# A change to a kernel

A Trainium2 kernel in raw Bass. Each change is traced through the code before it is run; then its result is given, and at the end why.

## The inputs

From the reference program:

~~~python
kernel_name = 'mk_cond_resid_d2_seqx_r2_b13ec0'
~~~

The reference program's inputs, by name, type and shape:

~~~text
x: float32 [8, 1024, 512]
cond_512: float32 [8, 256]
L0_cond_weight: float32 [512, 512]
L0_cond_bias: float32 [512]
L0_cond_affine_w: float32 [512, 256]
L0_cond_affine_b: float32 [512]
L1_cond_k_aff_w: float32 [512, 256]
L1_cond_k_aff_b: float32 [512]
L1_cond_k_w: float32 [512, 512]
L1_cond_k_b: float32 [512]
L1_cond_o_aff_w: float32 [512, 256]
L1_cond_o_aff_b: float32 [512]
L1_cond_o_w: float32 [512, 512]
L1_cond_o_b: float32 [512]
~~~

## The kernel

This version passes the check below. Lines that stand in the diff are not repeated here, as marked.

~~~python
from contextlib import ExitStack
import concourse.bass as bass
from concourse import mybir
F32 = mybir.dt.float32
F32R = mybir.dt.float32r
ALU = mybir.AluOpType
ACT = mybir.ActivationFunctionType
AX_X = mybir.AxisListType.X
P = 128
HEADS = 16
EPS = 1e-8
CLAMP = 256.0
DMA = 16
def build(nc, xT, condT, wT, affT, aff_b, lin_b, block_ones, token_mask, head_diag, dim_eye, outT):
    F, NT = xT.shape
    SD, B = condT.shape
    HD = F // HEADS
    KB = F // P
    SB = SD // P
    HR = P // HD
    T = 256
    N = NT // T
    PER_BATCH = NT // B // T
    TB = T // HR
    TG = P // HEADS
    NG = T // TG
    GJ = NG // HR
    NC = HEADS + HD
    SU = NG // GJ
# ... lines 30 to 35 stand in the diff
    L0, K, O = range(3)
    assert HR == 4 and TG == 8 and GJ * NC <= 512 and NG * HEADS == 512 and W == 2 * GJ
    xT_v = xT.rearrange("(k p) t -> p k t", p=P)
    outT_v = outT.rearrange("(k p) t -> p k t", p=P)
    with ExitStack() as ctx:
        def sb(name, shape, dt=F32):
            return ctx.enter_context(nc.sbuf_tensor(name, [P] + shape, dt))
        def ps(name, shape):
            return ctx.enter_context(nc.psum_tensor(name, [P] + shape, F32))
        def sem(name):
            return ctx.enter_context(nc.semaphore(name))
        w_hi = [sb(f"w_hi{l}", [KB, F], F32R) for l in range(3)]
        w_lo = [sb(f"w_lo{l}", [KB, F], F32R) for l in range(3)]
        style = [sb(f"style{l}", [KB, B]) for l in range(3)]
        style_sq = [sb(f"style_sq{l}", [KB, B]) for l in range(3)]
        demod = [sb(f"demod{l}", [KB, B]) for l in range(3)]
        norm = [sb(f"norm{l}", [KB, B]) for l in range(3)]
        affb_sb = [sb(f"affb{l}", [KB]) for l in range(3)]
        bias_sb = [sb(f"bias{l}", [KB]) for l in range(3)]
        cond_sb = sb("cond", [SB, B])
        ones_f = sb("ones_f", [P])
        ones_r = sb("ones_r", [P], F32R)
        tok_mask = sb("tok_mask", [TG])
# ... lines 59 to 68 stand in the diff
        mx = sb("mx", [NG])
        mx_hi, mx_lo = sb("mx_hi", [NG], F32R), sb("mx_lo", [NG], F32R)
        md_hi, md_lo = sb("md_hi", [NG, HEADS], F32R), sb("md_lo", [NG, HEADS], F32R)
        ex = sb("ex", [NG, HEADS])
        ex_hi, ex_lo = sb("ex_hi", [NG, HEADS], F32R), sb("ex_lo", [NG, HEADS], F32R)
        rcp = sb("rcp", [NG, HEADS])
        err = sb("err", [NG, HEADS])
        prob = sb("prob", [NG, HEADS])
# ... lines 77 to 103 stand in the diff
        a_xhi, v_xlo = sem("a_xhi"), sem("v_xlo")
        v_clip, v_x1 = sem("v_clip"), sem("v_x1")
        a_x1hi, v_x1lo = sem("a_x1hi"), sem("v_x1lo")
        a_krhs = sem("a_krhs")
        pe_s, a_sv = sem("pe_s"), sem("a_sv")
        v_max, v_mhi, v_mlo, v_diag = sem("v_max"), sem("v_mhi"), sem("v_mlo"), sem("v_diag")
        pe_c, v_sub, a_exp = sem("pe_c"), sem("v_sub"), sem("a_exp")
        v_ehi, v_elo, pe_d = sem("v_ehi"), sem("v_elo"), sem("pe_d")
        a_ln, a_rcp, v_err, v_rcp = sem("a_ln"), sem("a_rcp"), sem("v_err"), sem("v_rcp")
        v_prob, v_pbd = sem("v_prob"), sem("v_pbd")
        pe_pv, a_y, v_yr = sem("pe_pv"), sem("a_y"), sem("v_yr")
        a_yhi, v_ylo = sem("a_yhi"), sem("v_ylo")
        v_out = sem("v_out")
        def pe_steps(i):
            def blocks(l, c):
                return [("lin", l, c, m) for m in range(KB)] if 0 <= c < N else []
# ... lines 120 to 129 stand in the diff
                    block_no[step[1:]] = len(block_no)
        def done(l, c, m):
            return block_no[(l, c, m)] + 1
        block = ctx.enter_context(nc.Block())
        @block.sync
        def _(sp):
            def load_x(c):
# ... lines 137 to 154 stand in the diff
                c = i - 1
                if 0 <= c < N:
                    if c == 0:
                        sp.wait_ge(g_zero, 1)
# ... lines 159 to 168 stand in the diff
            for b in range(2):
# ... lines 170 to 215 stand in the diff
                pe.wait_ge(ld_kbd, DMA * HR * (c + 1))
                if c == 0:
                    pe.wait_ge(v_eye, 1)
                for j in range(SU):
                    if SU * c + j >= 2:
                        pe.wait_ge(a_sv, SU * c + j - 1)
                    for q in range(GJ):
                        for u in range(2):
                            g = j * W + 2 * q + u
                            mm = pe.matmul(s_ps[64 * u:64 * u + 64, j % 2, q * NC:(q + 1) * NC],
                                           k_bd[:, :, g], k_rhs[:, :, g], start=True, stop=True)
                    mm.then_inc(pe_s, 1)
            def over_token(c, ready, hi, lo, raised):
                pe.wait_ge(ready, c + 1)
                for r in (hi, lo):
                    mm = pe.matmul(cd_ps[:, :], ones_r[:, :], r[:, :, :].rearrange("p g h -> p (g h)"),
                                   start=(r is hi), stop=(r is lo))
                mm.then_inc(raised, 1)
            def pv(c):
                pe.wait_ge(v_pbd, c + 1)
                if c == 0:
                    pe.wait_ge(v_norm, 3)
                for q in range(GJ):
                    if q % PB == 0 and c:
                        pe.wait_ge(a_y, NPB * (c - 1) + q // PB + 1)
                    for j in range(HR):
                        grp = j * GJ + q
                        mm = pe.matmul(y_ps[HD * j:HD * (j + 1), q // PB, (q % PB) * P:(q % PB + 1) * P],
                                       sv_sb[:, c % 2, grp, HEADS:NC],
# ... lines 245 to 257 stand in the diff
                    elif step[0] == "scores":
                        scores(step[1])
                    elif step[0] == "max":
                        if step[1] == 0:
                            pe.wait_ge(a_ones, 1)
                        else:
                            pe.wait_ge(v_err, step[1])
                        over_token(step[1], v_diag, md_hi, md_lo, pe_c)
                    else:
                        over_token(step[1], v_elo, ex_hi, ex_lo, pe_d)
        @block.scalar
        def _(act):
            def evacuate(l, c, m, out):
                act.wait_ge(pe_lin, done(l, c, m))
                b = c // PER_BATCH
                src = lin_ps[:, block_no[(l, c, m)] % NLB, 0:T]
                if l == O:
# ... lines 275 to 317 stand in the diff
                act.wait_ge(a_ln, c + 1)
                act.activation(rcp[:], rcp[:], ACT.Exp, scale=-1.0).then_inc(a_rcp, 1)
            def x1_hi_of(c, h):
# ... lines 321 to 332 stand in the diff
                act.wait_ge(pe_s, SU * c + j + 1)
                act.activation(sv_sb[:, c % 2, j * GJ:(j + 1) * GJ, :],
                               s_ps[:, j % 2, 0:GJ * NC].rearrange("p (g n) -> p g n", n=NC),
                               ACT.Copy).then_inc(a_sv, 1)
            def evacuate_y(c, k):
                if c and k == 0:
                    act.wait_ge(v_yr, c)
                act.wait_ge(pe_pv, NPB * c + k + 1)
                act.activation(y_sb[:, :, :, k * 2 * PB:(k + 1) * 2 * PB].rearrange("p h b w -> p w b h"),
                               y_ps[:, k, :].rearrange("p (w b h) -> p w b h", b=HR, h=HEADS),
                               ACT.Copy).then_inc(a_y, 1)
            def exponentials(c):
# ... lines 345 to 416 stand in the diff
            def demod_of(l):
                dve.wait_ge(pe_norm, l + 1)
                dve.tensor_scalar(norm[l][:], y_ps[:, 1, l * KB * B:(l + 1) * KB * B]
# ... lines 420 to 440 stand in the diff
                        v = dve.tensor_copy(yr_sb[HD * hr:HD * (hr + 1), :, j * TB:(j + 1) * TB],
                                            y_v[HD * j:HD * (j + 1), hr::HR, :])
# ... lines 443 to 449 stand in the diff
                dve.tensor_tensor(x1h, x1h, x_sb[:, c % 2, h * half:(h + 1) * half], ALU.add).then_inc(v_x1, 1)
            def maxima(c):
                dve.wait_ge(a_sv, SU * (c + 1))
                dve.tensor_reduce(out=mx[:], in_=sv_sb[:, c % 2, :, 0:HEADS], axis=AX_X,
                                  op=ALU.max).then_inc(v_max, 1)
                dve.wait_ge(v_max, c + 1)
                dve.tensor_copy(mx_hi[:], mx[:]).then_inc(v_mhi, 1)
                dve.wait_ge(v_mhi, c + 1)
                dve.tensor_tensor(mx_lo[:], mx[:], mx_hi[:], ALU.subtract).then_inc(v_mlo, 1)
                dve.wait_ge(v_mlo, c + 1)
                for src, dst in ((mx_hi, md_hi), (mx_lo, md_lo)):
                    v = dve.tensor_tensor(dst[:], src[:].unsqueeze(2).to_broadcast([P, NG, HEADS]),
                                          diag[:].unsqueeze(1).to_broadcast([P, NG, HEADS]), ALU.mult)
                v.then_inc(v_diag, 1)
# ... lines 464 to 470 stand in the diff
                dve.tensor_tensor(err[:], rcp[:], cd_ps[:, :].rearrange("p (g h) -> p g h", h=HEADS),
                                  ALU.mult).then_inc(v_err, 1)
                dve.wait_ge(v_err, c + 1)
                dve.scalar_tensor_tensor(out=rcp[:], in0=err[:], scalar=2.0, in1=rcp[:],
                                         op0=ALU.subtract, op1=ALU.mult).then_inc(v_rcp, 1)
                dve.wait_ge(v_rcp, c + 1)
                dve.scalar_tensor_tensor(out=prob[:], in0=rcp[:], scalar=-1.0, in1=ex[:],
                                         op0=ALU.mult, op1=ALU.mult).then_inc(v_prob, 1)
            def spread_probabilities(c):
                dve.wait_ge(v_prob, c + 1)
                dve.wait_ge(pe_pv, NPB * c)
                for t in range(TG):
                    v = dve.tensor_scalar(p_bd[:, :, t, :], prob[:], tok_mask[:, t:t + 1], None, ALU.mult)
                v.then_inc(v_pbd, 1)
            def subtract_maxima(c):
                dve.wait_ge(pe_c, c + 1)
                dve.tensor_tensor(ex[:], sv_sb[:, c % 2, :, 0:HEADS],
                                  cd_ps[:, :].rearrange("p (g h) -> p g h", h=HEADS),
                                  ALU.subtract).then_inc(v_sub, 1)
            def split_exponentials(c):
                dve.wait_ge(a_exp, c + 1)
# ... lines 492 to 537 stand in the diff
def kernel(**inputs):
    import numpy as np
    import concourse.bacc as bacc
    from concourse.bass_utils import run_bass_kernel_spmd
    x = np.asarray(inputs["x"])
    B, L, F = x.shape
    part = np.arange(P)
    cols = lambda v: np.ascontiguousarray(np.asarray(v).reshape(F // P, P).T)
    turned = lambda a: np.ascontiguousarray(np.asarray(a).T)
    arrays = {"xT": turned(x.reshape(B * L, F)), "condT": turned(inputs["cond_512"])}
    for l, (w, aw, ab, b) in enumerate(_LAYERS):
        arrays[f"wT{l}"], arrays[f"affT{l}"] = turned(inputs[w]), turned(inputs[aw])
        arrays[f"aff_b{l}"], arrays[f"lin_b{l}"] = cols(inputs[ab]), cols(inputs[b])
    HD = F // HEADS
    arrays["block_ones"] = (part[:, None] // HEADS == part[None, :] // HEADS).astype(np.float32)
    arrays["token_mask"] = (part[:, None] // HEADS == np.arange(P // HEADS)[None, :]).astype(np.float32)
    arrays["head_diag"] = (part[:, None] % HEADS == np.arange(HEADS)[None, :]).astype(np.float32)
    arrays["dim_eye"] = (part[:, None] % HD == np.arange(HD)[None, :]).astype(np.float32)
    nc = bacc.Bacc("TRN2", target_bir_lowering=False, num_devices=1)
    d = {n: nc.dram_tensor(n, a.shape, mybir.dt.from_np(a.dtype), kind="ExternalInput").ap() for n, a in arrays.items()}
    outT = nc.dram_tensor("outT", (F, B * L), F32, kind="ExternalOutput").ap()
    three = lambda n: [d[f"{n}{l}"] for l in range(3)]
    build(nc, d["xT"], d["condT"], three("wT"), three("affT"), three("aff_b"), three("lin_b"),
          d["block_ones"], d["token_mask"], d["head_diag"], d["dim_eye"], outT)
    r = run_bass_kernel_spmd(nc, [arrays], core_ids=[0])
    return np.ascontiguousarray(r.results[0]["outT"].T).reshape(B, L, F)
~~~

## The check

Each version is built for the chip and then run in the instruction-level simulator with its race detector on. The run must end, and the outputs must be finite and agree with the reference within bounds. A version can fail by a data race, a semaphore race, a deadlock, NaN or inf, wrong values, a read of memory that it has not written, or a refusal by the build. The simulator fills memory that was never written with NaN and refuses most reads of bytes that still belong to an earlier tile.

## Change 1, to the kernel above

~~~diff
--- before.py
+++ after.py
@@ -30,6 +30,8 @@
     PB = 512 // P
     NPB = GJ // PB
     W = TB // HR
+    DEPTH = 4
+    NX1 = DEPTH + 1
     NLB = 3
     GAIN = (float(SD) ** -0.5, 1.0, 1.0)
     SCALE = float(HD) ** -0.5
@@ -59,10 +61,10 @@
         diag = sb("diag", [HEADS])
         eye = sb("eye", [HD])
         x_sb = sb("x", [2, KB, T])
-        x1_sb = sb("x1", [4, KB, T])
+        x1_sb = sb("x1", [NX1, KB, T])
         x_hi, x_lo = sb("x_hi", [KB, T], F32R), sb("x_lo", [KB, T], F32R)
         x1_hi, x1_lo = sb("x1_hi", [KB, T], F32R), sb("x1_lo", [KB, T], F32R)
-        kx_sb = sb("kx", [KB, T])
+        kx_sb = sb("kx", [2, KB, T])
         k_rhs = sb("k_rhs", [NC, TB])
         k_bd = sb("k_bd", [HR * HEADS, TB])
         sv_sb = sb("sv", [2, NG, NC])
@@ -77,27 +79,29 @@
         p_bd = sb("p_bd", [NG, TG, HEADS])
         y_sb = sb("y", [HEADS, HR, W])
         yr_sb = sb("yr", [KB, T])
-        y_hi, y_lo = sb("y_hi", [KB, T], F32R), sb("y_lo", [KB, T], F32R)
+        y_hi, y_lo = sb("y_hi", [2, KB, T], F32R), sb("y_lo", [2, KB, T], F32R)
         o_sb = sb("o", [2, KB, T])
         aff_v = [k_rhs[:, :, :].rearrange("p a b -> p (a b)")[:, l * SB * F:(l + 1) * SB * F]
                  .rearrange("p (s f) -> p s f", s=SB) for l in range(3)]
         pbd_flat = p_bd[:, :, :, :].rearrange("p a b c -> p (a b c)")
-        w_raw = [pbd_flat[:, 0:KB * F], pbd_flat[:, KB * F:2 * KB * F], sb("w_raw2", [KB * F])[:, :]]
-        w_raw = [w.rearrange("p (k f) -> p k f", k=KB) for w in w_raw]
-        w_sq = sb("w_sq", [KB, F])
+        kbd_flat = k_bd[:, :, :].rearrange("p a b -> p (a b)")
+        x1_flat = x1_sb[:, 1:NX1].rearrange("p n k t -> p (n k t)")
+        *w_raw, w_sq0, w_sq1, w_sq2 = [v[:, h * KB * F:(h + 1) * KB * F].rearrange("p (k f) -> p k f", k=KB)
+                                       for v in (pbd_flat, kbd_flat, x1_flat) for h in range(2)]
+        w_sq = [w_sq0, w_sq1, w_sq2]
         lin_ps = ps("lin_ps", [NLB, 512])
         s_ps = ps("s_ps", [2, 512])
         cd_ps = ps("cd_ps", [512])
         y_ps = ps("y_ps", [NPB, 512])
         ld_const = [sem(f"ld_const{l}") for l in range(3)]
-        ld_small = sem("ld_small")
+        ld_first, ld_small = sem("ld_first"), sem("ld_small")
         ld_x = [sem(f"ld_x{i}") for i in range(2)]
         ld_kbd = sem("ld_kbd")
         st_o = [sem(f"st_o{i}") for i in range(2)]
         g_zero = sem("g_zero")
         v_eye = sem("v_eye")
         pe_style, v_style = sem("pe_style"), sem("v_style")
-        v_ssq, v_wsq = sem("v_ssq"), sem("v_wsq")
+        v_ssq, v_wsq, g_wsq = sem("v_ssq"), sem("v_wsq"), sem("g_wsq")
         pe_norm, v_norm, a_norm, v_demod = sem("pe_norm"), sem("v_norm"), sem("a_norm"), sem("v_demod")
         a_whi, v_wlo, a_ones = sem("a_whi"), sem("v_wlo"), sem("a_ones")
         pe_lin, a_lin = sem("pe_lin"), sem("a_lin")
@@ -120,10 +124,12 @@
             def one(step, c):
                 return [(step, c)] if 0 <= c < N else []
             l0, k, h = blocks(L0, i), blocks(K, i), KB // 2
-            return (l0 + [("setup", K)] * (i == 0) + one("sum", i - 2) + blocks(O, i - 3) + one("scores", i - 1)
-                    + k[:h] + one("pv", i - 2) + k[h:] + one("max", i - 1) + [("setup", O)] * (i == 0))
+            o = blocks(O, i - 4)
+            return (l0[:h] + one("max", i - 2) + l0[h:] + [("setup", K)] * (i == 0)
+                    + o[:1] + one("sum", i - 2) + o[1:] + k + [("setup", O)] * (i == 0)
+                    + one("scores", i - 1) + one("pv", i - 2))
         block_no = {}
-        ITER = N + 3
+        ITER = N + DEPTH
         for i in range(ITER):
             for step in pe_steps(i):
                 if step[0] == "lin":
@@ -137,18 +143,19 @@
                 if c >= 2:
                     sp.wait_ge(v_x1, 2 * (c - 1))
                 sp.dma_start(x_sb[:, c % 2], xT_v[:, :, c * T:(c + 1) * T]).then_inc(ld_x[c % 2], DMA)
-            sp.dma_start(cond_sb[:], condT.rearrange("(s p) b -> p s b", p=P)).then_inc(ld_small, DMA)
-            sp.dma_start(aff_v[0], affT[0].rearrange("(s p) f -> p s f", p=P)).then_inc(ld_small, DMA)
+            def load_affine(l, landed):
+                sp.dma_start(aff_v[l], affT[l].rearrange("(s p) f -> p s f", p=P)).then_inc(landed, DMA)
+                sp.dma_start(affb_sb[l][:], aff_b[l]).then_inc(landed, DMA)
+            sp.dma_start(cond_sb[:], condT.rearrange("(s p) b -> p s b", p=P)).then_inc(ld_first, DMA)
+            load_affine(L0, ld_first)
+            load_x(0)
+            for l in (K, O):
+                sp.dma_start(w_raw[l], wT[l].rearrange("(k p) f -> p k f", p=P)).then_inc(ld_const[l], DMA)
+                load_affine(l, ld_small)
+            for l in range(3):
+                sp.dma_start(bias_sb[l][:], lin_b[l]).then_inc(ld_small, DMA)
             for src, dst in [(block_ones, ones_f), (token_mask, tok_mask), (head_diag, diag), (dim_eye, eye)]:
                 sp.dma_start(dst[:], src).then_inc(ld_small, DMA)
-            for l in range(3):
-                sp.dma_start(affb_sb[l][:], aff_b[l]).then_inc(ld_small, DMA)
-                sp.dma_start(bias_sb[l][:], lin_b[l]).then_inc(ld_small, DMA)
-            for l in (1, 2):
-                sp.dma_start(aff_v[l], affT[l].rearrange("(s p) f -> p s f", p=P)).then_inc(ld_small, DMA)
-            load_x(0)
-            for l in (1, 2):
-                sp.dma_start(w_raw[l], wT[l].rearrange("(k p) f -> p k f", p=P)).then_inc(ld_const[l], DMA)
             for i in range(ITER):
                 if i + 1 < N:
                     load_x(i + 1)
@@ -159,10 +166,10 @@
                     else:
                         sp.wait_ge(pe_s, SU * c)
                     for tb in range(HR):
-                        sp.wait_ge(a_krhs, HR * c + tb + 1)
+                        sp.wait_ge(a_krhs, 2 * (HR * c + tb + 1))
                         sp.dma_start(k_bd[HD * tb:HD * (tb + 1), tb * HEADS:(tb + 1) * HEADS, :],
                                      k_rhs[HD * tb:HD * (tb + 1), 0:HEADS, :]).then_inc(ld_kbd, DMA)
-                c = i - 3
+                c = i - 4
                 if 0 <= c < N:
                     sp.wait_ge(v_out, 2 * (c + 1))
                     sp.dma_start(outT_v[:, :, c * T:(c + 1) * T], o_sb[:, c % 2]).then_inc(st_o[c % 2], DMA)
@@ -170,46 +177,57 @@
                 sp.wait_ge(st_o[b], DMA * len(range(b, N, 2)))
         @block.gpsimd
         def _(pool):
+            for l in (K, O):
+                pool.wait_ge(ld_const[l], DMA)
+                pool.tensor_tensor(w_sq[l], w_raw[l], w_raw[l], ALU.mult).then_inc(g_wsq, 1)
+            pool.wait_ge(g_wsq, 2)
+            pool.wait_ge(a_whi, 3)
+            pool.wait_ge(v_wlo, 3)
+            pool.wait_ge(pe_norm, 1)
             pool.memset(k_bd[:, :, :], 0.0).then_inc(g_zero, 1)
         @block.tensor
         def _(pe):
-            operands = {L0: (x_hi, x_lo), K: (x1_hi, x1_lo), O: (y_hi, y_lo)}
+            operands = {L0: (x_hi, x_lo), K: (x1_hi, x1_lo)}
             split = {L0: (a_xhi, v_xlo), K: (a_x1hi, v_x1lo), O: (a_yhi, v_ylo)}
             def linear(l, c, m):
                 n = block_no[(l, c, m)]
                 if m == 0:
-                    pe.wait_ge(split[l][0], (c + 1) * (2 if l == K else 1))
-                    pe.wait_ge(split[l][1], (c + 1) * (2 if l == K else 1))
+                    pe.wait_ge(split[l][0], 2 * (c + 1))
+                    pe.wait_ge(split[l][1], 2 * (c + 1))
                     if c == 0:
                         pe.wait_ge(a_whi, l + 1)
                         pe.wait_ge(v_wlo, l + 1)
                 if n >= NLB:
                     pe.wait_ge(a_lin, n - NLB + 1)
-                hi, lo = operands[l]
+                hi, lo = (y_hi[:, c % 2], y_lo[:, c % 2]) if l == O else operands[l]
                 passes = [(k, w, r) for k in range(KB)
                           for w, r in ((w_hi[l], hi), (w_hi[l], lo), (w_lo[l], hi))]
                 for q, (k, w, r) in enumerate(passes):
                     mm = pe.matmul(lin_ps[:, n % NLB, 0:T], w[:, k, m * P:(m + 1) * P], r[:, k, :],
                                    start=(q == 0), stop=(q == len(passes) - 1))
                 mm.then_inc(pe_lin, 1)
-            def styles():
-                pe.wait_ge(ld_small, DMA * SMALL)
-                for l in range(3):
-                    for m in range(KB):
-                        for s in range(SB):
-                            mm = pe.matmul(y_ps[:, 0, (l * KB + m) * B:(l * KB + m + 1) * B],
-                                           aff_v[l][:, s, m * P:(m + 1) * P], cond_sb[:, s, :],
-                                           start=(s == 0), stop=(s == SB - 1))
-                    mm.then_inc(pe_style, 1)
+            def styles(l):
+                pe.wait_ge(ld_first, DMA * FIRST)
+                if l:
+                    pe.wait_ge(ld_small, DMA * SMALL)
+                    pe.wait_ge(v_style, l)
+                for m in range(KB):
+                    for s in range(SB):
+                        mm = pe.matmul(y_ps[:, 0, (l * KB + m) * B:(l * KB + m + 1) * B],
+                                       aff_v[l][:, s, m * P:(m + 1) * P], cond_sb[:, s, :],
+                                       start=(s == 0), stop=(s == SB - 1))
+                mm.then_inc(pe_style, 1)
             def norms(l):
                 pe.wait_ge(v_ssq, l + 1)
-                pe.wait_ge(v_wsq, l + 1)
-                if l:
+                if l == L0:
+                    pe.wait_ge(v_wsq, 1)
+                else:
+                    pe.wait_ge(g_wsq, l)
                     pe.wait_ge(v_norm, l)
                 for m in range(KB):
                     for k in range(KB):
                         mm = pe.matmul(y_ps[:, 1, (l * KB + m) * B:(l * KB + m + 1) * B],
-                                       w_sq[:, k, m * P:(m + 1) * P], style_sq[l][:, k, :],
+                                       w_sq[l][:, k, m * P:(m + 1) * P], style_sq[l][:, k, :],
                                        start=(k == 0), stop=(k == KB - 1))
                 mm.then_inc(pe_norm, 1)
             def scores(c):
@@ -245,13 +263,14 @@
                                        p_bd[:, grp].rearrange("p t h -> p (t h)"), start=True, stop=True)
                     if q % PB == PB - 1:
                         mm.then_inc(pe_pv, 1)
-            styles()
+            styles(L0)
             norms(L0)
             for i in range(ITER):
                 for step in pe_steps(i):
                     if step[0] == "lin":
                         linear(*step[1:])
                     elif step[0] == "setup":
+                        styles(step[1])
                         norms(step[1])
                     elif step[0] == "pv":
                         pv(step[1])
@@ -275,43 +294,51 @@
                     src = src.rearrange("p (j b w) -> p j b w", j=HR, b=HR)
                 act.activation(out, src, ACT.Identity, bias=bias_sb[l][:, m:m + 1],
                                scale=demod[l][:, m, b:b + 1]).then_inc(a_lin, 1)
-            def hi_part(l, c, out, src, k0, k1, raised):
+            def hi_part(l, c, h, out, src, raised):
                 b = c // PER_BATCH
-                for k in range(k0, k1):
+                for k in range(h * KB // 2, (h + 1) * KB // 2):
                     a = act.activation(out[:, k], src[:, k], ACT.Copy, scale=style[l][:, k, b:b + 1])
                 a.then_inc(raised, 1)
-            def x_hi_of(c):
+            def x_hi_of(c, h):
                 act.wait_ge(ld_x[c % 2], DMA * (c // 2 + 1))
                 if c:
                     act.wait_ge(pe_lin, done(L0, c - 1, KB - 1))
-                hi_part(L0, c, x_hi, x_sb[:, c % 2], 0, KB, a_xhi)
+                hi_part(L0, c, h, x_hi, x_sb[:, c % 2], a_xhi)
             def layer_setup(l):
                 act.wait_ge(ld_const[l], DMA)
                 act.activation(w_hi[l][:], w_raw[l], ACT.Copy).then_inc(a_whi, 1)
             def roots(l):
                 act.wait_ge(v_norm, l + 1)
                 act.activation(norm[l][:], norm[l][:], ACT.Sqrt).then_inc(a_norm, 1)
-            def copy_k(c, tb):
-                if tb == 0:
+            def copy_k(c, part):
+                tb, h = part // 2, part % 2
+                if part == 0:
                     act.wait_ge(a_lin, done(K, c, KB - 1))
                     if c == 0:
                         act.wait_ge(pe_style, 3)
                     else:
                         act.wait_ge(pe_s, SU * c)
-                for hr in range(HR):
+                for hr in range(h * HR // 2, (h + 1) * HR // 2):
                     a = act.activation(k_rhs[HD * tb:HD * (tb + 1), hr:HEADS:HR, :],
-                                       kx_sb[HD * hr:HD * (hr + 1), :, tb * TB:(tb + 1) * TB], ACT.Copy)
+                                       kx_sb[HD * hr:HD * (hr + 1), c % 2, :, tb * TB:(tb + 1) * TB], ACT.Copy)
                 a.then_inc(a_krhs, 1)
             act.dma_start(w_raw[0], wT[0].rearrange("(k p) f -> p k f", p=P)).then_inc(ld_const[0], DMA)
             layer_setup(L0)
             act.wait_ge(v_style, 1)
-            x_hi_of(0)
+            x_hi_of(0, 0)
+            x_hi_of(0, 1)
+            roots(L0)
             layer_setup(K)
-            layer_setup(O)
             act.wait_ge(ld_small, DMA * SMALL)
             act.activation(ones_r[:], ones_f[:], ACT.Copy).then_inc(a_ones, 1)
-            roots(L0)
             act.wait_ge(v_demod, 1)
+            def roots_of_k(_):
+                layer_setup(O)
+                roots(K)
+                act.wait_ge(v_demod, 2)
+            def roots_of_o(_):
+                roots(O)
+                act.wait_ge(v_demod, 3)
             def guess_reciprocal(c):
                 act.wait_ge(pe_d, c + 1)
                 act.activation(rcp[:], cd_ps[:, :].rearrange("p (g h) -> p g h", h=HEADS), ACT.Ln).then_inc(a_ln, 1)
@@ -321,12 +348,12 @@
                 if c and h == 0:
                     act.wait_ge(pe_lin, done(K, c - 1, KB - 1))
                 act.wait_ge(v_x1, 2 * c + h + 1)
-                hi_part(K, c, x1_hi, x1_sb[:, c % 4], h * KB // 2, (h + 1) * KB // 2, a_x1hi)
-            def y_hi_of(c):
+                hi_part(K, c, h, x1_hi, x1_sb[:, c % NX1], a_x1hi)
+            def y_hi_of(c, h):
                 act.wait_ge(v_yr, c + 1)
-                if c:
-                    act.wait_ge(pe_lin, done(O, c - 1, KB - 1))
-                hi_part(O, c, y_hi, yr_sb, 0, KB, a_yhi)
+                if c >= 2:
+                    act.wait_ge(pe_lin, done(O, c - 2, KB - 1))
+                hi_part(O, c, h, y_hi[:, c % 2], yr_sb, a_yhi)
             def evacuate_scores(c, j):
                 if c >= 2 and j == 0:
                     act.wait_ge(pe_pv, NPB * (c - 1))
@@ -345,72 +372,63 @@
                 act.wait_ge(v_sub, c + 1)
                 act.activation(ex[:], ex[:], ACT.Exp, scale=SCALE).then_inc(a_exp, 1)
             for i in range(ITER):
-                c0, c1, c2, c3 = (i - s if 0 <= i - s < N else None for s in range(4))
-                if c1 is not None:
-                    copy_k(c1, 1)
-                if c0 is not None and c0 >= 4:
-                    act.wait_ge(v_out, 2 * (c0 - 3))
-                for m in range(KB):
-                    if c0 is not None:
-                        evacuate(L0, c0, m, x1_sb[:, c0 % 4, m])
-                    if c3 is not None and m == 0:
-                        y_hi_of(c3)
-                    if c1 is not None and m in (1, 2):
-                        copy_k(c1, m + 1)
-                if c2 is not None:
-                    guess_reciprocal(c2)
-                if i == 0:
-                    roots(K)
-                    act.wait_ge(v_demod, 2)
-                if c3 is not None and c3 >= 2:
-                    act.wait_ge(st_o[c3 % 2], DMA * (c3 // 2))
-                for m in range(KB):
-                    if c3 is not None:
-                        evacuate(O, c3, m, o_sb[:, c3 % 2, m].rearrange("p (b j w) -> p j b w", b=HR, j=HR))
-                    if c0 is not None and m < 2:
-                        x1_hi_of(c0, m)
-                for j in range(SU):
-                    if c1 is not None:
-                        evacuate_scores(c1, j)
-                    if i + 1 < N and j == 1:
-                        x_hi_of(i + 1)
-                for m in range(KB):
-                    if c0 is not None:
-                        evacuate(K, c0, m, kx_sb[:, m])
-                    if c2 is not None and m == KB // 2 - 1:
-                        for k in range(NPB):
-                            evacuate_y(c2, k)
-                if i == 0:
-                    roots(O)
-                    act.wait_ge(v_demod, 3)
-                if c0 is not None:
-                    copy_k(c0, 0)
-                if c1 is not None:
-                    exponentials(c1)
+                c0, c1, c2, c3, c4 = range(i, i - 5, -1)
+                if 5 <= i < N:
+                    act.wait_ge(v_out, 2 * (i - 4))
+                if i == 1:
+                    act.wait_ge(pe_norm, 3)
+                def l0_out(c, m):
+                    evacuate(L0, c, m, x1_sb[:, c % NX1, m])
+                def k_out(c, m):
+                    if m == 0 and c >= 2:
+                        act.wait_ge(a_krhs, 2 * HR * (c - 1))
+                    evacuate(K, c, m, kx_sb[:, c % 2, m])
+                def o_out(c, m):
+                    if m == 0 and c >= 2:
+                        act.wait_ge(st_o[c % 2], DMA * (c // 2))
+                    evacuate(O, c, m, o_sb[:, c % 2, m].rearrange("p (b j w) -> p j b w", b=HR, j=HR))
+                order = [
+                    (c0, l0_out, 0), (c1, copy_k, 2), (c0, l0_out, 1), (c1, copy_k, 3), (c0, l0_out, 2),
+                    (c2, exponentials), (c0, l0_out, 3), (0 - i, roots_of_k), (c0, x1_hi_of, 0),
+                    (c4, o_out, 0), (c0, x1_hi_of, 1), (c2, guess_reciprocal), (c4, o_out, 1),
+                    (c1, copy_k, 4), (c4, o_out, 2), (c1, copy_k, 5), (c4, o_out, 3), (c1, copy_k, 6),
+                    (c0, k_out, 0), (c1, copy_k, 7), (c0, k_out, 1), (c0, k_out, 2), (c0, k_out, 3),
+                    (0 - i, roots_of_o),
+                    (i + 1, x_hi_of, 0), (c1, evacuate_scores, 0), (i + 1, x_hi_of, 1),
+                    (c1, evacuate_scores, 1), (c3, y_hi_of, 0), (c1, evacuate_scores, 2), (c3, y_hi_of, 1),
+                    (c1, evacuate_scores, 3), (c2, evacuate_y, 0), (c0, copy_k, 0), (c2, evacuate_y, 1),
+                    (c0, copy_k, 1)]
+                if i >= N:
+                    order = [(c1, copy_k, p) for p in range(2, 2 * HR)] + [
+                        (c2, exponentials), (c4, o_out, 0), (c2, guess_reciprocal), (c4, o_out, 1), (c4, o_out, 2),
+                        (c4, o_out, 3), (c3, y_hi_of, 0), (c3, y_hi_of, 1)] + [
+                        (c1, evacuate_scores, j) for j in range(SU)] + [(c2, evacuate_y, 0), (c2, evacuate_y, 1)]
+                for c, step, *args in order:
+                    if 0 <= c < N:
+                        step(c, *args)
         @block.vector
         def _(dve):
-            def lo_part(l, c, out, src, hi, k0, k1, raised):
+            def lo_part(l, c, h, out, src, hi, made, raised):
                 b = c // PER_BATCH
-                for k in range(k0, k1):
+                dve.wait_ge(made, 2 * c + h + 1)
+                for k in range(h * KB // 2, (h + 1) * KB // 2):
                     v = dve.scalar_tensor_tensor(out=out[:, k], in0=src[:, k], scalar=style[l][:, k, b:b + 1],
                                                  in1=hi[:, k], op0=ALU.mult, op1=ALU.subtract)
                 v.then_inc(raised, 1)
-            def x_lo_of(c):
-                dve.wait_ge(a_xhi, c + 1)
-                lo_part(L0, c, x_lo, x_sb[:, c % 2], x_hi, 0, KB, v_xlo)
+            def x_lo_of(c, h):
+                lo_part(L0, c, h, x_lo, x_sb[:, c % 2], x_hi, a_xhi, v_xlo)
+            def x1_lo_of(c, h):
+                lo_part(K, c, h, x1_lo, x1_sb[:, c % NX1], x1_hi, a_x1hi, v_x1lo)
+            def y_lo_of(c, h):
+                lo_part(O, c, h, y_lo[:, c % 2], yr_sb, y_hi[:, c % 2], a_yhi, v_ylo)
             def style_of(l):
-                dve.wait_ge(pe_style, 3)
+                dve.wait_ge(pe_style, l + 1)
                 dve.scalar_tensor_tensor(
                     out=style[l][:], in0=y_ps[:, 0, l * KB * B:(l + 1) * KB * B].rearrange("p (k b) -> p k b", b=B),
                     scalar=GAIN[l], in1=affb_sb[l][:].unsqueeze(2).to_broadcast([P, KB, B]),
                     op0=ALU.mult, op1=ALU.add).then_inc(v_style, 1)
                 dve.wait_ge(v_style, l + 1)
                 dve.tensor_tensor(style_sq[l][:], style[l][:], style[l][:], ALU.mult).then_inc(v_ssq, 1)
-            def squares(l):
-                dve.wait_ge(ld_const[l], DMA)
-                if l:
-                    dve.wait_ge(pe_norm, l)
-                dve.tensor_tensor(w_sq[:], w_raw[l], w_raw[l], ALU.mult).then_inc(v_wsq, 1)
             def weights_lo(l):
                 dve.wait_ge(a_whi, l + 1)
                 dve.tensor_tensor(w_lo[l][:], w_raw[l], w_hi[l][:], ALU.subtract).then_inc(v_wlo, 1)
@@ -420,21 +438,22 @@
                                   .rearrange("p (k b) -> p k b", b=B), EPS, None, ALU.add).then_inc(v_norm, 1)
                 dve.wait_ge(a_norm, l + 1)
                 dve.reciprocal(demod[l][:], norm[l][:]).then_inc(v_demod, 1)
+            dve.wait_ge(ld_const[L0], DMA)
+            dve.tensor_tensor(w_sq[L0], w_raw[L0], w_raw[L0], ALU.mult).then_inc(v_wsq, 1)
+            dve.wait_ge(ld_first, DMA * FIRST)
+            style_of(L0)
+            weights_lo(L0)
+            x_lo_of(0, 0)
+            x_lo_of(0, 1)
+            demod_of(L0)
+            weights_lo(K)
             dve.wait_ge(ld_small, DMA * SMALL)
-            for l in range(3):
-                style_of(l)
-            squares(L0)
-            weights_lo(L0)
-            x_lo_of(0)
-            demod_of(L0)
-            squares(K)
-            weights_lo(K)
-            dve.wait_ge(v_style, 3)
-            dve.tensor_copy(k_rhs[:, HEADS:NC, :], eye[:].unsqueeze(2).to_broadcast([P, HD, TB])).then_inc(v_eye, 1)
-            def copy_y(c, tiles):
+            style_of(K)
+            def copy_y(c, h):
+                tiles = range(h * HR // 2, (h + 1) * HR // 2)
                 dve.wait_ge(a_y, NPB * (c + 1))
                 if c:
-                    dve.wait_ge(a_yhi, c)
+                    dve.wait_ge(a_yhi, 2 * c)
                 y_v = y_sb[:, :, :, :].rearrange("p h b w -> p h (b w)")
                 for j in tiles:
                     for hr in range(HR):
@@ -443,7 +462,7 @@
                 if HR - 1 in tiles:
                     v.then_inc(v_yr, 1)
             def make_x1(c, h):
-                x1h = x1_sb[:, c % 4, h * half:(h + 1) * half]
+                x1h = x1_sb[:, c % NX1, h * half:(h + 1) * half]
                 dve.wait_ge(a_lin, done(L0, c, (h + 1) * half - 1))
                 dve.tensor_scalar(x1h, x1h, CLAMP, -CLAMP, ALU.min, ALU.max).then_inc(v_clip, 1)
                 dve.wait_ge(v_clip, 2 * c + h + 1)
@@ -464,7 +483,7 @@
             def finish(c, h):
                 oh = o_sb[:, c % 2, h * half:(h + 1) * half]
                 dve.wait_ge(a_lin, done(O, c, (h + 1) * half - 1))
-                dve.tensor_tensor(oh, oh, x1_sb[:, c % 4, h * half:(h + 1) * half], ALU.add).then_inc(v_out, 1)
+                dve.tensor_tensor(oh, oh, x1_sb[:, c % NX1, h * half:(h + 1) * half], ALU.add).then_inc(v_out, 1)
             half = KB // 2
             def refine_reciprocal(c):
                 dve.wait_ge(a_rcp, c + 1)
@@ -492,46 +511,30 @@
                 dve.tensor_copy(ex_hi[:], ex[:]).then_inc(v_ehi, 1)
                 dve.wait_ge(v_ehi, c + 1)
                 dve.tensor_tensor(ex_lo[:], ex[:], ex_hi[:], ALU.subtract).then_inc(v_elo, 1)
+            def demod_of_k(_):
+                demod_of(K)
+                weights_lo(O)
+            def demod_of_o(_):
+                style_of(O)
+                dve.tensor_copy(k_rhs[:, HEADS:NC, :], eye[:].unsqueeze(2).to_broadcast([P, HD, TB])).then_inc(v_eye, 1)
+                demod_of(O)
             for i in range(ITER):
-                c0, c1, c2, c3 = (i - s if 0 <= i - s < N else None for s in range(4))
-                if c2 is not None:
-                    split_exponentials(c2)
-                if c0 is not None:
-                    make_x1(c0, 0)
-                if c3 is not None:
-                    dve.wait_ge(a_yhi, c3 + 1)
-                    lo_part(O, c3, y_lo, yr_sb, y_hi, 0, KB, v_ylo)
-                if c0 is not None:
-                    make_x1(c0, 1)
-                    if i == 0:
-                        demod_of(K)
-                        squares(O)
-                        weights_lo(O)
-                if c2 is not None:
-                    refine_reciprocal(c2)
-                if c3 is not None:
-                    finish(c3, 0)
-                if c0 is not None:
-                    for h in range(2):
-                        dve.wait_ge(a_x1hi, 2 * c0 + h + 1)
-                        lo_part(K, c0, x1_lo, x1_sb[:, c0 % 4], x1_hi, h * half, (h + 1) * half, v_x1lo)
-                if c3 is not None:
-                    finish(c3, 1)
-                if c2 is not None:
-                    spread_probabilities(c2)
-                if i + 1 < N:
-                    x_lo_of(i + 1)
-                if c1 is not None:
-                    maxima(c1)
-                if i == 0:
-                    demod_of(O)
-                if c2 is not None:
-                    copy_y(c2, range(HR // 2))
-                if c1 is not None:
-                    subtract_maxima(c1)
-                if c2 is not None:
-                    copy_y(c2, range(HR // 2, HR))
-SMALL = 14
+                c0, c1, c2, c3, c4 = range(i, i - 5, -1)
+                order = [
+                    (c2, subtract_maxima), (c0, make_x1, 0), (c2, split_exponentials), (c0, make_x1, 1),
+                    (0 - i, demod_of_k), (c3, copy_y, 0), (c0, x1_lo_of, 0), (c0, x1_lo_of, 1),
+                    (0 - i, demod_of_o),
+                    (c2, refine_reciprocal), (c4, finish, 0), (c2, spread_probabilities), (c4, finish, 1),
+                    (c3, copy_y, 1), (i + 1, x_lo_of, 0), (i + 1, x_lo_of, 1),
+                    (c3, y_lo_of, 0), (c3, y_lo_of, 1), (c1, maxima)]
+                if i >= N:
+                    order = [(c2, subtract_maxima), (c2, split_exponentials), (c3, copy_y, 0),
+                             (c2, refine_reciprocal), (c2, spread_probabilities), (c3, copy_y, 1),
+                             (c4, finish, 0), (c4, finish, 1), (c3, y_lo_of, 0), (c3, y_lo_of, 1), (c1, maxima)]
+                for c, step, *args in order:
+                    if 0 <= c < N:
+                        step(c, *args)
+FIRST, SMALL = 3, 11
 _LAYERS = (("L0_cond_weight", "L0_cond_affine_w", "L0_cond_affine_b", "L0_cond_bias"),
            ("L1_cond_k_w", "L1_cond_k_aff_w", "L1_cond_k_aff_b", "L1_cond_k_b"),
            ("L1_cond_o_w", "L1_cond_o_aff_w", "L1_cond_o_aff_b", "L1_cond_o_b"))
~~~

### Trace

1. Hunks in order.
- Constants: `DEPTH = 4`, `NX1 = 5`.
- Buffers: `x1_sb` gets 5 slots, `kx_sb`, `y_hi`, `y_lo` get 2.
- Aliases: `w_raw[0]`, `w_raw[1]` lie in `p_bd`; `w_raw[2]`, `w_sq[L0]` in `k_bd`; `w_sq[K]`, `w_sq[O]` in `x1_sb` slots 1 to 4. New semaphores `ld_first`, `g_wsq`.
- `pe_steps`: new order, O lags by 4, `ITER = N + 4`.
- SP: loads split over `ld_first` and `ld_small`; `a_krhs` target doubled; store lag 4.
- Pool: squares K and O weights, waits, then zeroes `k_bd`.
- PE: `split` targets `2 * (c + 1)`; `styles(l)` per layer; `norms` waits on `g_wsq`.
- ACT: halves for `hi_part` and `copy_k`; table-driven order.
- DVE: halves for `lo_part`; `style_of` waits `pe_style >= l + 1`; the `eye` copy moves into `demod_of_o`; `FIRST, SMALL = 3, 11`.

2. Shapes. HR = 4 gives HD = 32, F = 512, KB = 4, TB = 64, NG = 32, GJ = 8, SU = 4, NPB = 2, KB*F = 2048. `p_bd` holds 32*8*16 = 4096, `k_bd` 64*64 = 4096, four `x1_sb` slots 4096. Each alias pair fits exactly.

3. Space per partition. Added: 4 KiB (`x1_sb`), 4 (`kx_sb`), 8 (`y_hi`, `y_lo`). Removed: `w_raw2` and `w_sq`, 16 KiB. Net zero.

4. Load counts. `ld_first`: cond, `aff_v[0]`, `affb_sb[0]` = 3. `ld_small`: 2*2 + 3 + 4 = 11. Every wait is for the full count, the only value that means all data landed by the Trainium skill, "DMA: Bandwidth & Descriptors". `bias_sb[L0]` is first read by `l0_out` after ACT's `ld_small` wait.

5. Is `k_bd` zeroed under a reader? `w_raw[O]` readers: Pool's square (`g_wsq >= 2`), `layer_setup(O)` (`a_whi >= 3`), `weights_lo(O)` (`v_wlo >= 3`). `w_sq[L0]` reader: `norms(L0)` (`pe_norm >= 1`). All four waits precede the memset, and SP waits `g_zero` before the first `k_bd` DMA. Pool's operands are SBUF fp32, legal there.

6. Is `x1_sb` slot 1 overwritten while it holds `w_sq[K]`? Slots 1, 2 hold `w_sq[K]`, slots 3, 4 `w_sq[O]`. The first write is `l0_out(1, 0)` at i = 1, behind `act.wait_ge(pe_norm, 3)`. Slot reuse: i = 5 writes slot 0 after `v_out >= 2`, both `finish(0, h)`, issued by DVE at i = 4. The earlier DVE read `x1_lo_of(0)` is covered because `l0_out(5)` waits on a `pe_lin` count past K(0), which waited `v_x1lo`.

7. `p_bd` is first written by `spread_probabilities(0)`, behind `v_prob`, which descends from `scores(0)`, `ld_kbd`, `g_zero`, and so from all weight readers of step 5.

8. PSUM `y_ps` bank 0. `styles(K)` waits `v_style >= 1`, `styles(O)` waits `v_style >= 2`; DVE's `style_of(l)` waits `pe_style >= l + 1`. Writes and reads alternate. Bank 1 alternates through `v_norm` and `pe_norm`. `pv(0)` waits `v_norm >= 3`, which follows `norms(O)`, `v_ssq >= 3`, `v_style >= 3`.

9. The `eye` copy. Removed line: `dve.wait_ge(v_style, 3)` before it. `aff_v` lives in `k_rhs`. The copy now follows `style_of(O)`, which itself contains `wait_ge(pe_style, 3)` and `wait_ge(v_style, 3)`. The affine readers are finished before the write.

10. Deadlock at i = 0? PE: L0 blocks, `styles(K)`, `norms(K)`, K blocks, `styles(O)`, `norms(O)`. DVE before the loop does `style_of(K)`, needing `pe_style >= 2`, hence the four L0 blocks; block 3 needs `a_lin >= 1`, from `l0_out(0, 0)`, needing `v_demod >= 1`, already raised. ACT `roots_of_k` needs `v_norm >= 2` from `demod_of_k`, after `make_x1(0, 1)`, whose `l0_out` steps precede. `demod_of_o` waits `pe_style >= 3`, after K blocks; these need `x1_lo_of(0, h)`, issued earlier, and ACT's `k_out`, before `roots_of_o`. No cycle.

11. Steady trip, i = 5. PE: L0(5) m0, m1, max(3), m2, m3, O(1) m0, sum(3), O m1 to m3, K(5), scores(4), pv(3). ACT evacuates L0, O, K in the same order, so `a_lin` counts match `block_no`. max(3) needs `maxima(3)` from DVE's trip 4 and `v_err >= 3`, also trip 4. sum(3) needs `split_exponentials(3)`, behind `exponentials(3)` and `make_x1(5, 0)`, both reachable. K(5) needs `x1_lo_of(5)`, behind `copy_y(2, 0)`, whose `a_y >= 6` and `a_yhi >= 4` come from ACT's trip 4. scores(4) needs `copy_k(4, 7)`, after `k_out(5, 0)`, which does not depend on scores. `x_hi_of(6)` needs L0(5) only. `y_hi_of(2)` needs `copy_y(2, 1)`, behind `finish(1, 1)`, available. `copy_k(5, 0)` waits `pe_s >= 20`, raised by scores(4). The tail order for i >= N keeps the same producers ahead of consumers, and O(N-1) runs at i = N+3 < ITER.

12. `kx_sb` reuse: `k_out(c, 0)` waits `a_krhs >= 8 * (c - 1)`, all eight parts of chunk c-2, the slot's last readers. SP's target `2 * (4c + tb + 1)` equals parts 2tb and 2tb+1 done. `y_hi`, `y_lo` slot c % 2 waits for O(c-2).

13. Is `yr_sb` overwritten under `y_lo_of`? `y_lo_of(c, h)` runs late in trip c+3 on DVE; `copy_y(c+1, 0)` writes `yr_sb` in trip c+4. Its waits are `a_y >= 2(c+2)` and `a_yhi >= 2(c+1)`, which cover ACT's reads only. Is any wait downstream of `v_ylo >= 2(c+1)`? O(c) m0 waits for it, but runs in PE trip c+4 after max(c+2). DVE waits before the copy in a middle trip: `pe_c`, `a_lin` for L0 blocks, `a_exp`, `v_clip`, `v_ehi`. None passes through O(c). The self-waits `v_max`, `v_mhi`, `v_mlo`, `v_clip`, `v_ehi` are on DVE instructions issued after `y_lo_of`. This is a same-engine write after read; the Trainium skill, "PSUM — Partial Sum Buffer", states VectorE's queue is strict FIFO, and `dve.wait_ge(v_ehi, c + 1)` shows a later DVE instruction completed. On the last chunk c+1 = N-1 (trip N+2), c2 = N is absent, and trip N+1 has no `maxima` (c1 = N). Then `y_lo_of(N-2, 1)` is followed directly by `copy_y(N-1, 0)`, whose waits `a_y >= 2N` and `a_yhi >= 2(N-1)` do not descend from `v_ylo`. Nothing but issue order separates the read of `yr_sb` from the write.

14. Does issue order suffice? The skill's page "VectorE: DVE Perf Modes" measures only read-after-write as unsafe and says the next op does not start until the pipe empties, while warning that this is no visibility fence. For write after read the Trainium skill does not say. The last read, k = 3, and the first write, k all, columns 0 to 63, partitions 0 to 31, overlap.

15. `sv_sb`: `evacuate_scores(c)` waits `pe_pv >= 2(c-1)`, which descends from `subtract_maxima(c-2)`. `ex`: `subtract_maxima(c)` waits `pe_c`, behind `v_err >= c`; `prob(c-1)` reads `ex` after that, and `maxima(c)` with its self-waits, feeding `v_diag`, lies between. `cd_ps`: sum(c) follows `v_sub` through `a_exp`, `v_elo`.

16. Weighing. Counts, aliases, banks and progress close. One access pair stays open: `y_lo_of(N-2)` reading `yr_sb` against `copy_y(N-1, h)` writing it, adjacent on DVE in the tail with no semaphore between. Every other chunk has a self-wait between them, the last has none. The forecast is a data race on `yr_sb` in trip N+2; a pass would need same-engine write after read to count as ordered.

Verdict before the run: it fails with a data race (chance of passing: 42 in 100).

### Result

The version failed with a data race.

~~~text
RaceCondition: Single-core race (core 0)
WRITE(yr) without proper synchronization with prior op READ(yr) which is DVE instruction #1686, but this WRITE is only synchronized with DVE instructions through #1683.
Prior Instruction I-14728 : DVE TensorScalarPtr wait:S[a_yhi]>=61 out=[dt.float32r@y_lo_set:[[2048, 128], [1, 256]]] in=[dt.float32@yr_set:[[1024, 128], [1, 256]], dt.float32@style2_set+7:[[32, 128], [1, 1]], dt.float32r@y_hi_set:[[2048, 128], [1, 256]]] op0=AluOpType.mult reverse0=False op1=AluOpType.subtract reverse1=False apply_transpose=False is_tensor_scalar_addr=False is_scalar_tensor_tensor=True is_tensor_tensor_scan=False negate_second_output=False 
Current Instruction I-14735 : DVE TensorCopy wait:S[a_yhi]>=62 out=[dt.float32@yr_set:[[1024, 32], [256, 4], [1, 64]]] in=[dt.float32@y_set:[[1024, 32], [256, 4], [1, 64]]] 
~~~

## Trying a fix

Step 13 found it. READ #1686, `a_yhi >= 61`, is `y_lo_of(30, 0)`; the WRITE, `a_yhi >= 62`, is `copy_y(31, 0)`. Sync through #1683 matches `v_yr`, with two `finish` operations between. `copy_y` must wait for `v_ylo` at `2 * c`, covering both halves of the previous chunk.

~~~diff
--- before.py
+++ after.py
@@ -455,4 +455,5 @@
                 if c:
                     dve.wait_ge(a_yhi, 2 * c)
+                    dve.wait_ge(v_ylo, 2 * c)
                 y_v = y_sb[:, :, :, :].rearrange("p h b w -> p h (b w)")
                 for j in tiles:
~~~

The new wait orders all four reads in both halves of `y_lo_of(c - 1)` before either `copy_y(c, h)` writes `yr_sb`. Its count is exactly `2 * c`, raised by instructions already issued on the same queue, so no cycle or space cost arises. The other in-place scratch buffers have waits on `v_prob`, `v_rcp`, `v_mlo` or `pe_c`. The remaining risk is a fault in the last two trips that the stop hid; those mostly repeat steady waits. Chance of passing: 90 in 100.

The patched version passed the check.

The pass confirms that the missing order was the fault and that no second one stood behind it in the simulator; on a chip the patched version was not run. The wait cures it without excess: each copy writes into all four k blocks, which both `y_lo` halves read, so the full `2 * c` is needed.

## Why change 1 failed

The rule behind the message: a DVE write needs a wait or an explicit drain after an earlier DVE instruction's read of the same bytes; the wait may descend from that read or from a DVE compute instruction after it, and queue order is not counted.

The original kernel had the same `a_y` and `a_yhi` waits, but `finish(c3, 0)` preceded `copy_y(c2, ...)`. Its `a_lin` wait descends from the wait on `v_ylo` in `linear`. Change 1 places `finish(c4, 0)` after `copy_y(c3, 0)`, so that path no longer comes before the copy.

Harm on a chip is unsettled. The Trainium skill, "VectorE: DVE Perf Modes", measures a stale read after write and says that an op that is not held starts earlier.

The trace in hindsight. Step 11 is too strong in saying that `x_hi_of(6)` needs L0(5) only: it also waits on `ld_x`, and `load_x(6)` waits for `v_x1 >= 10`, which DVE raises in trip 4, so the step's finding of progress stands.

Step 13 decided the case and holds. The message reports a k = 0 read, where step 14 cited k = 3; the copy spans all four k, so both overlap.

The runs settle the doubt of steps 14 and 16 for the checker, and the patched version shows that the wait on `v_ylo` is enough there. They settle nothing for the chip. Step 14 left out its page's remark that an op that is not held starts earlier.

To carry over. When a software pipeline's lags or tail order change, run the last trips with the skipped steps removed. For each single-slot buffer read and then rewritten on DVE, find an explicit drain or a wait that descends from the last read or from a DVE compute instruction issued after it; self-waits of neighbouring steps that cover middle trips can vanish in the tail.
